# A change to a kernel

A Trainium2 kernel in Tile for eight cores. Each change is traced through the code before it is run; then its result is given, and at the end why.

## The inputs

From the reference program:

~~~python
kernel_name = 'mk_xattn_seq_d1_seqx_r4_661fa9'
~~~

The reference program's inputs, by name, type and shape, before any split over the cores:

~~~text
x: bfloat16 [32, 256, 256]
ctx_768: bfloat16 [32, 256, 192]
L0_xattn_Wq1: bfloat16 [256, 1024]
L0_xattn_Wk1: bfloat16 [256, 1024]
L0_xattn_Wv1: bfloat16 [256, 1024]
L0_xattn_Wo1: bfloat16 [1024, 256]
L0_xattn_bo1: bfloat16 [256]
L0_xattn_Wq2: bfloat16 [256, 1024]
L0_xattn_Wk2: bfloat16 [192, 1024]
L0_xattn_Wv2: bfloat16 [192, 1024]
L0_xattn_Wo2: bfloat16 [1024, 256]
L0_xattn_bo2: bfloat16 [256]
L0_xattn_Wp: bfloat16 [256, 2048]
L0_xattn_bp: bfloat16 [2048]
L0_xattn_W2: bfloat16 [1024, 256]
L0_xattn_b2: bfloat16 [256]
L0_xattn_g1: bfloat16 [256]
L0_xattn_be1: bfloat16 [256]
L0_xattn_g2: bfloat16 [256]
L0_xattn_be2: bfloat16 [256]
L0_xattn_g3: bfloat16 [256]
L0_xattn_be3: bfloat16 [256]
~~~

## The kernel

This version passes the check below.

~~~python
import concourse.bass as bass
from concourse import mybir
from concourse.libnrt import PhysicalAddress, get_dma_mask_from_physical, logical_to_physical_core_id
from concourse.masks import make_identity
ACT = mybir.ActivationFunctionType
ALU = mybir.AluOpType
F32 = mybir.dt.float32
BF = mybir.dt.bfloat16
NB = 4
H = 16
EPS = 1e-5
P = "L0_xattn_"
GROUPS = ((0, 1, 2), (3, 4, 5), (6, 7))
def input_shard_spec():
    c = ("core_a", "core_b", "hbm")
    return {"x": (c, None, None), "ctx_768": (c, None, None)}
def kernel(tc, ins, outs):
    nc = tc.nc
    out = outs[0]
    pe, act, dve, pool, sp = nc.tensor, nc.scalar, nc.vector, nc.gpsimd, nc.sync
    with (
        tc.sbuf_pool(name="const", bufs=1) as cp,
        tc.sbuf_pool(name="work", bufs=2) as wp,
        tc.sbuf_pool(name="att", bufs=2) as ap_,
    ):
        psum = {}
        with tc.block(name="main", schedule_with_timeline_sim=True):
            everyone = [list(range(8))]
            every = cp.tile([128, 8, NB, 512], BF, name="every")
            counts = cp.tile([128, 8], F32, name="counts")
            x_sb = cp.tile([128, NB, 2, 256], BF, name="x_sb")
            c_sb = cp.tile([128, NB, 2, 384], BF, name="c_sb")
            mine = x_sb
            def xload(b):
                sp.dma_start(out=x_sb[:, b], in_=ins["x"][b].rearrange("(t p) d -> p t d", p=128))
            def cload(b, eng=sp):
                eng.dma_start(out=c_sb[:, b, :, 0:192], in_=ins["ctx_768"][b].rearrange("(t p) d -> p t d", p=128))
            def cdup(b, eng):
                eng.tensor_copy(c_sb[:, b, :, 192:384], c_sb[:, b, :, 0:192])
            def wload(name, eng, kp=128, split=1, later=False):
                w = ins[P + name]
                K, N = w.shape
                t = cp.tile([kp, K // kp, N], BF, name="w_" + name)
                n = N // split
                def part(s):
                    eng.dma_start(out=t[:, :, s * n:(s + 1) * n],
                                  in_=w[:, s * n:(s + 1) * n].rearrange("(k p) n -> p k n", p=kp))
                if later:
                    return t, [lambda s=s: part(s) for s in range(split)]
                for s in range(split):
                    part(s)
                return t
            def halfload(name):
                w = ins[P + name]
                t = cp.tile([128, 3, w.shape[1]], BF, name="w_" + name)
                def first():
                    sp.dma_start(out=t[:, 0], in_=w[0:128])
                    sp.dma_start(out=t[0:64, 1], in_=w[128:192])
                def second():
                    sp.dma_start(out=t[64:128, 1], in_=w[0:64])
                    sp.dma_start(out=t[:, 2], in_=w[64:192])
                return t, first, second
            def colload(name, n, eng):
                t0 = cp.tile([128, n], BF, name="cb_" + name)
                with nc.allow_non_contiguous_dma(reason="tiny column vectors"):
                    eng.dma_start(out=t0[:], in_=ins[P + name][:].rearrange("(k p) -> p k", p=128))
                t = cp.tile([128, n], F32, name="cf_" + name)
                pool.tensor_copy(t[:], t0[:])
                return t
            def rowload(name, eng):
                t = cp.tile([128, 256], BF, name="rb_" + name)
                eng.dma_start(out=t[:], in_=ins[P + name][:].partition_broadcast(128))
                return t
            xload(0)
            cload(0, act)
            g1 = colload("g1", 2, sp)
            be1 = colload("be1", 2, act)
            ident = cp.tile([128, 128], BF, name="ident")
            zeros = cp.tile([128, 512], BF, name="zeros")
            dve.memset(zeros[:], 0.0)
            make_identity(nc, ident[:])
            mhalf = cp.tile([128, 2], F32, name="mhalf")
            dve.memset(mhalf[:], -0.5)
            cdup(0, dve)
            Wk2, step1, k2_rest = halfload("Wk2")
            step1()
            Wq1, q_halves = wload("Wq1", act, split=2, later=True)
            Wk1, k_halves = wload("Wk1", sp, split=2, later=True)
            for q_half, k_half in zip(q_halves, k_halves):
                q_half()
                k_half()
            Wv1 = wload("Wv1", act)
            xload(1)
            Wv2, step1, step2 = halfload("Wv2")
            step1()
            step2()
            k2_rest()
            Wo1 = wload("Wo1", sp)
            bo1 = rowload("bo1", sp)
            g2, be2 = colload("g2", 2, sp), colload("be2", 2, sp)
            Wq2 = wload("Wq2", sp)
            xload(2)
            cload(1)
            bo2 = rowload("bo2", sp)
            Wo2 = wload("Wo2", sp)
            g3, be3 = colload("g3", 2, sp), colload("be3", 2, sp)
            xload(3)
            cload(2)
            cload(3)
            Wp = wload("Wp", sp)
            W2 = wload("W2", sp)
            bp = colload("bp", 16, sp)
            b2 = rowload("b2", sp)
            x1s = {}
            xb = cp.tile([128, NB, 2, 256], F32, name="xb")
            x2b = xb
            h3T = cp.tile([128, 2, NB * 256], BF, name="h3T")
            att_in, oTs = {}, {}
            rcs = cp.tile([128, NB, 2, 8, 4], F32, name="rcs")
            def evac(o, i, who):
                if who[0] == "a":
                    act.copy(o, i)
                else:
                    dve.tensor_copy(o, i)
            with tc.psum_pool(name="ps", bufs=1) as ps, tc.manual_schedule(engines={mybir.EngineType.PE}):
                def fill(dt=F32):
                    return psum["fill"](dt)
                psum["fill"] = lambda dt: ps.tile([128, 512 if dt == F32 else 1024], dt, name="f", tag="f", bufs=4)
                def ln_stats(src):
                    mv = wp.tile([128, 2, 2], F32, name="mv", bufs=4)
                    for t in range(2):
                        st = wp.tile([128, 6], F32, name="st", bufs=4)
                        dve.bn_stats(st[:], src[:, t])
                        dve.bn_aggr(mv[:, t], st[:])
                    ve = wp.tile([128, 2], F32, name="ve", bufs=4)
                    rs = wp.tile([128, 2], F32, name="rs", bufs=4)
                    pool.tensor_scalar_add(ve[:], mv[:, :, 1], EPS)
                    pool.tensor_tensor(rs[:], ve[:], mhalf[:], ALU.pow)
                    h = wp.tile([128, 2, 256], BF, name="h", bufs=4)
                    for t in range(2):
                        dve.tensor_scalar(h[:, t], src[:, t], mv[:, t, 0:1], rs[:, t:t + 1], ALU.subtract, ALU.mult)
                    return h
                def ln_T(h, g, be, hT, col0):
                    pt = fill(BF)
                    for k in range(2):
                        for t in range(2):
                            c0 = k * 256 + t * 128
                            pe.transpose(pt[:, c0:c0 + 128], h[:, t, k * 128:(k + 1) * 128], ident[:])
                    for k in range(2):
                        dve.tensor_scalar(hT[:, k, col0:col0 + 256], pt[:, k * 256:(k + 1) * 256],
                                          g[:, k:k + 1], be[:, k:k + 1], ALU.mult, ALU.add)
                def projT(W, rhs, dst):
                    def one(j, who):
                        pt = fill()
                        for m in range(2):
                            mm = 2 * j + m
                            for k in range(2):
                                pe.matmul(pt[:, m * 256:(m + 1) * 256], W[:, k, mm * 128:(mm + 1) * 128], rhs[:, k],
                                          start=(k == 0), stop=(k == 1))
                        evac(dst[:, 2 * j:2 * j + 2].rearrange("p a b -> p (a b)"), pt[:], who)
                    return [(0.525, lambda who, j=j: one(j, who)) for j in range(4)]
                def projV(W, lhs, dst):
                    def one(t, half, who):
                        pt = fill()
                        for k in range(2):
                            pe.matmul(pt[:], lhs[:, k, t * 128:(t + 1) * 128], W[:, k, half * 512:(half + 1) * 512],
                                      start=(k == 0), stop=(k == 1))
                        evac(dst[:, t, half * 8:half * 8 + 8, 0:64], pt[:].rearrange("p (h d) -> p h d", d=64), who)
                    return [(0.525, lambda who, t=t, half=half: one(t, half, who)) for half in range(2) for t in range(2)]
                def halves(W, s, g):
                    return W[64 * g:64 * g + 64, s]
                def evac2(outs, pts, who):
                    for o, pt, e in zip(outs, pts, who):
                        evac(o, pt, e)
                def projT2(W, cT, dst):
                    def one(j, who):
                        pts = [fill(), fill()]
                        for m in range(2):
                            for s in range(3):
                                for g in range(2):
                                    mm = 4 * j + 2 * g + m
                                    pe.matmul(pts[g][:, m * 256:(m + 1) * 256], halves(W, s, g)[:, mm * 128:(mm + 1) * 128],
                                              halves(cT, s, g), start=(s == 0), stop=(s == 2))
                        evac2([dst[:, 4 * j + 2 * g:4 * j + 2 * g + 2].rearrange("p a b -> p (a b)") for g in range(2)],
                              [pt[:] for pt in pts], who)
                    return [(0.79, lambda who, j=j: one(j, who)) for j in range(2)]
                def projV2(W, cT, dst):
                    def one(half, who):
                        pts = [fill(), fill()]
                        for s in range(3):
                            for g in range(2):
                                pe.matmul(pts[g][:], halves(cT, s, g)[:, g * 128:(g + 1) * 128],
                                          halves(W, s, g)[:, half * 512:(half + 1) * 512], start=(s == 0), stop=(s == 2))
                        evac2([dst[:, g, half * 8:half * 8 + 8, 0:64] for g in range(2)],
                              [pt[:].rearrange("p (h d) -> p h d", d=64) for pt in pts], who)
                    return [(0.79, lambda who, half=half: one(half, who)) for half in range(2)]
                def projT2_first(W, cT, dst):
                    def one(j, who):
                        pt = fill()
                        for m in range(2):
                            mm = 2 * j + m
                            pe.matmul(pt[:, m * 256:(m + 1) * 256], W[:, 0, mm * 128:(mm + 1) * 128], cT[:, 0], start=True, stop=False)
                            pe.matmul(pt[:, m * 256:(m + 1) * 256], W[0:64, 1, mm * 128:(mm + 1) * 128], cT[0:64, 1], start=False, stop=True)
                        evac(dst[:, 2 * j:2 * j + 2].rearrange("p a b -> p (a b)"), pt[:], who)
                    return [(0.525, lambda who, j=j: one(j, who)) for j in range(4)]
                def ctx_T(c, cT):
                    pt = fill(BF)
                    for t in range(2):
                        for s in range(3):
                            c0 = s * 256 + t * 128
                            pe.transpose(pt[:, c0:c0 + 128], c[:, t, s * 128:(s + 1) * 128], ident[:])
                    dve.tensor_copy(cT[:].rearrange("p a b -> p (a b)"), pt[:, 0:768])
                def newV(name):
                    V = ap_.tile([128, 2, H, 65], BF, name=name)
                    pool.memset(V[:, :, :, 64:65], 1.0)
                    return V
                def stA(b):
                    h = ln_stats(x_sb[:, b])
                    pool.tensor_tensor(xb[:, b, 0], x_sb[:, b, 0], bo1[:], ALU.add)
                    pool.tensor_tensor(xb[:, b, 1], x_sb[:, b, 1], bo1[:], ALU.add)
                    hT = wp.tile([128, 2, 256], BF, name="hT")
                    qT = ap_.tile([128, 8, 256], BF, name="qT")
                    kT = ap_.tile([128, 8, 256], BF, name="kT")
                    V = newV("V")
                    att_in[b, 1] = (qT, kT, V)
                    qs, ks, vs = projT(Wq1, hT, qT), projT(Wk1, hT, kT), projV(Wv1, hT, V)
                    return [(0.26, lambda who: ln_T(h, g1, be1, hT, 0))] + qs + ks + vs
                def stKV2(b):
                    cT = wp.tile([128, 3, 256], BF, name="cT")
                    qT = ap_.tile([128, 8, 256], BF, name="qT2")
                    kT = ap_.tile([128, 8, 256], BF, name="kT2")
                    V = newV("V2")
                    att_in[b, 2] = (qT, kT, V)
                    if b:
                        cdup(b, pool)
                    ks = projT2(Wk2, cT, kT) if b else projT2_first(Wk2, cT, kT)
                    return [(0.4, lambda who: ctx_T(c_sb[:, b], cT))] + ks + projV2(Wv2, cT, V)
                def oproj(oT, Wo, qt, resid, dst):
                    pt = fill()
                    for c in range(8):
                        pe.matmul(pt[:, 0:256], oT[:, c, qt * 128:(qt + 1) * 128], Wo[:, c], start=(c == 0), stop=(c == 7))
                    dve.tensor_tensor(dst[:, qt], pt[:, 0:256], resid[:, qt], ALU.add)
                def stO1(b, hs):
                    x1 = wp.tile([128, 2, 256], F32, name="x1", bufs=3)
                    def o(qt):
                        oproj(oTs[b, 1], Wo1, qt, xb[:, b], x1)
                        if qt == 1:
                            hs["h"] = ln_stats(x1)
                            x1b = wp.tile([128, 2, 256], F32, name="x1b", bufs=3)
                            for t in range(2):
                                pool.tensor_tensor(x1b[:, t], x1[:, t], bo2[:], ALU.add)
                            x1s[b] = x1b
                    return [(1.05, lambda who: o(0)), (1.05, lambda who: o(1))]
                def stQ2(b, hs):
                    h2T = wp.tile([128, 2, 256], BF, name="h2T")
                    return [(0.26, lambda who: ln_T(hs["h"], g2, be2, h2T, 0))] + projT(Wq2, h2T, att_in[b, 2][0])
                def stO2(b, hs):
                    x2 = wp.tile([128, 2, 256], F32, name="x2")
                    def stats():
                        hs["h"] = ln_stats(x2)
                        for t in range(2):
                            pool.tensor_tensor(x2b[:, b, t], x2[:, t], b2[:], ALU.add)
                    def o(qt):
                        oproj(oTs[b, 2], Wo2, qt, x1s[b], x2)
                        if qt == 1 and b != 2:
                            stats()
                    hs["stats"] = stats
                    return [(1.05, lambda who: o(0)), (1.05, lambda who: o(1)),
                            (0.26, lambda who: ln_T(hs["h"], g3, be3, h3T, b * 256))]
                def du_S(b, layer, j):
                    qT, kT, V = att_in[b, layer]
                    Es = []
                    Ss = [ps.tile([128, 2, 2, 256], F32, name="s", tag="s", bufs=2) for _ in range(2)]
                    for i, S in enumerate(Ss):
                        p = 2 * j + i
                        for kt in range(2):
                            for h in range(2):
                                pe.matmul(S[:, h, kt], kT[64 * h:64 * h + 64, p, kt * 128:(kt + 1) * 128],
                                          qT[64 * h:64 * h + 64, p], start=True, stop=True)
                    for S in Ss:
                        E = ap_.tile([128, 2, 2, 256], BF, name="E", bufs=4)
                        act.activation(E[:].rearrange("p h k q -> p (h k q)"), S[:].rearrange("p h k q -> p (h k q)"),
                                       ACT.Exp, scale=0.125)
                        Es.append(E)
                    return Es
                def du_PV(b, layer, p, E):
                    V = att_in[b, layer][2]
                    pv = ps.tile([128, 512], F32, name="pv", tag="f", bufs=4)
                    for qt in range(2):
                        for h in range(2):
                            c0 = (2 * qt + h) * 65
                            for kt in range(2):
                                pe.matmul(pv[:, c0:c0 + 65], E[:, h, kt, qt * 128:(qt + 1) * 128], V[:, kt, 2 * p + h],
                                          start=(kt == 0), stop=(kt == 1))
                    v3 = pv[:, 0:260].rearrange("p (a d) -> p a d", d=65)
                    rc = rcs[:, b, layer - 1, p]
                    dve.reciprocal(rc, v3[:, :, 64])
                    o = ap_.tile([128, 2, 128], BF, name="o", bufs=4)
                    dve.tensor_tensor(o[:].rearrange("p q (h d) -> p (q h) d", d=64), v3[:, :, 0:64],
                                      rc.unsqueeze(2).broadcast_to([128, 4, 64]), ALU.mult)
                    return o
                def du_T(units):
                    tt = fill(BF)
                    for i, (b, layer, p, o) in enumerate(units):
                        for qt in range(2):
                            pe.transpose(tt[:, i * 256 + qt * 128:i * 256 + (qt + 1) * 128], o[:, qt], ident[:])
                    b, layer, p, _ = units[0]
                    if p == 0:
                        oTs[b, layer] = ap_.tile([128, 8, 256], BF, name="oT", bufs=3)
                    dve.tensor_copy(oTs[b, layer][:, p:p + 2].rearrange("p a b -> p (a b)"), tt[:, 0:512])
                load = {"a": 0.0, "v": 0.0}
                def run(item, who=None):
                    cost, f, kind = item
                    if kind == "k":
                        load["a"] += 0.48
                        load["v"] += 0.6
                        f("va")
                        return
                    if kind != "e":
                        f("v")
                        load["v"] += {"t": 0.6, "c": 0.4, "o": 0.7}[kind]
                        return
                    who = who or min("av", key=lambda e: load[e])
                    load[who] += 0.48 if who == "a" else 0.6
                    f(who)
                SLOTS = [(0, 1), (1, 1), (0, 2), (2, 1), (1, 2), (3, 1), (2, 2), (3, 2)]
                start = {k: 4 * i for i, k in enumerate(SLOTS)}
                todo = []
                def add(release, deadline, units, kind, get):
                    todo.append([release, deadline, len(todo), units, kind, get])
                issued = set()
                lazy, hs3 = {}, {}
                def part(key, make, i):
                    def get():
                        if key not in lazy:
                            lazy[key] = make()
                        return lazy[key][i]
                    get.key, get.first = key, i == 0
                    return get
                def proj_deadlines(s):
                    return [s - 1.6, s - 0.6, s + 0.4, s + 1.4], [s, s, s + 2, s + 2]
                for b in range(NB):
                    s1, s2 = start[b, 1], start[b, 2]
                    mk = lambda b=b: stA(b)
                    r1 = start[b - 2, 1] + 5 if b >= 2 else -9
                    dk, dv = proj_deadlines(s1)
                    add(r1 - 1, s1 - 2 if b else -5, 0.5, "t", part(("A", b), mk, 0))
                    for j in range(4):
                        first = b == 0 and j == 0
                        add(r1, -3 if first else dk[j], 1, "e", part(("A", b), mk, 1 + j))
                        add(r1, -2 if first else dk[j], 1, "e", part(("A", b), mk, 5 + j))
                        add(r1, dv[j], 1, "e", part(("A", b), mk, 9 + j))
                    mk = lambda b=b: stKV2(b)
                    r2 = start[b - 2, 2] + 5 if b >= 2 else -9
                    dk, dv = proj_deadlines(s2)
                    early = b == 0
                    add(r2 - 1, -6 if early else s2 - 3, 0.8, "c", part(("K", b), mk, 0))
                    for j in range(4 if early else 0):
                        add(r2, (-4, -4, -2.5, dk[3])[j], 1, "e", part(("K", b), mk, 1 + j))
                    for j in range(2):
                        if not early:
                            add(r2, s2 + (-2, 0)[j], 1.5, "k", part(("K", b), mk, 1 + j))
                        add(r2, s2 + (-1, 1)[j], 1.5, "k", part(("K", b), mk, (5 if early else 3) + j))
                    hs = {}
                    mo = lambda b=b, hs=hs: stO1(b, hs)
                    mq = lambda b=b, hs=hs, kv=part(("K", b), lambda b=b: stKV2(b), 0): kv() and stQ2(b, hs)
                    add(s1 + 5, max(s1 + 5, s2 - 5), 2, "o", part(("O", b), mo, 0))
                    add(s1 + 5, max(s1 + 5, s2 - 5), 2, "o", part(("O", b), mo, 1))
                    add(s1 + 6, max(s1 + 6, s2 - 3), 0.5, "t", part(("Q", b), mq, 0))
                    for j in range(4):
                        add(s1 + 7, s2 + j - 2.6, 1, "e", part(("Q", b), mq, 1 + j))
                    hs = hs3[b] = {}
                    mp = lambda b=b, hs=hs: stO2(b, hs)
                    add(s2 + 5, (s2 + 12 if b else s2 + 11), 2, "o", part(("P", b), mp, 0))
                    add(s2 + 5, (s2 + 13 if b else s2 + 11), 2, "o", part(("P", b), mp, 1))
                    add(s2 + 8, s2 + 13, 0.5, "t", part(("P", b), mp, 2))
                order = {"A": 0, "K": 0, "Q": 0, "O": 0, "P": 0}
                def pick(i, budget):
                    got = []
                    while True:
                        paired = any(t[4] == "k" for t in got)
                        ready = sorted((t for t in todo if t[0] <= i and (t[4] not in "ek" or t[5].key in issued)
                                        and not (paired and t[4] == "k")), key=lambda t: (t[1], t[2]))
                        if not ready or (ready[0][1] > i and sum(t[3] for t in got) + ready[0][3] > budget + 0.3):
                            break
                        todo.remove(ready[0])
                        got.append(ready[0])
                    return got
                def fills_for(i, last):
                    units = sum(t[3] for t in todo if t[0] <= last)
                    got = pick(i, units / (last + 1 - i))
                    rank = {"k": 3, "e": 0, "o": 1, "c": 2, "t": 2}
                    got.sort(key=lambda t: rank[t[4]])
                    return [(t[3], t[5], t[4]) for t in got]
                def issue(t, who=None):
                    cost, get, kind = t
                    issued.add(get.key)
                    run((cost, get()[1], kind), who)
                pend = {}
                def du(spec, fills):
                    fills = list(fills)
                    for e in load:
                        load[e] = max(0.0, load[e] - 3.9)
                    Es = du_S(*spec) if spec else None
                    if Es:
                        load["a"] += 1.85
                    first = [f for f in fills if f[2] == "e"]
                    def one(who):
                        if first:
                            f = first.pop(0)
                            fills.remove(f)
                            issue(f, who)
                        elif any(f[2] == "g" for f in fills):
                            f = next(f for f in fills if f[2] == "g")
                            fills.remove(f)
                            f[1]()
                    if "T" in pend:
                        du_T(pend.pop("T"))
                        load["v"] += 0.35
                    one("v")
                    prev = pend.pop("E", None)
                    Ts = []
                    if prev:
                        pb, pl, pj, pE = prev
                        for k in range(2):
                            Ts.append((pb, pl, 2 * pj + k, du_PV(pb, pl, 2 * pj + k, pE[k])))
                            load["v"] += 0.45
                    for f in fills:
                        if f[2] == "g":
                            f[1]()
                        else:
                            issue(f)
                    if Ts:
                        pend["T"] = Ts
                    if Es:
                        pend["E"] = (*spec, Es)
                warm = fill()
                for _ in range(9):
                    pe.matmul(warm[:], zeros[:, 0:128], zeros[:], start=True, stop=True)
                stA0 = part(("A", 0), lambda: stA(0), 0)
                stA0()
                pre = sorted((t for t in todo if t[1] < -1.7), key=lambda t: (t[1], t[2]))
                for t in pre:
                    todo.remove(t)
                    issue((t[3], t[5], t[4]))
                n_du = 4 * len(SLOTS)
                for i, (b, layer) in enumerate(SLOTS):
                    for j in range(4):
                        ff = fills_for(4 * i + j, n_du - 1)
                        print('DU', 4*i+j, [(f[1].key, f[2]) for f in ff])
                        du((b, layer, j), ff)
                def geglu(fT, t0, n, lo, ms=range(8), between=()):
                    rhs = [h3T[:, k, t0:t0 + n] for k in range(2)]
                    for m in ms:
                        pg, pa = psum["s"]()[:, 0].rearrange("p k q -> p (k q)"), psum["fill"](F32)
                        for half, pt in ((1, pg), (0, pa)):
                            mm = m + 8 * half
                            for k in range(2):
                                pe.matmul(pt[:, 0:n], Wp[:, k, mm * 128:(mm + 1) * 128], rhs[k],
                                          start=(k == 0), stop=(k == 1))
                        ge = wp.tile([128, 512], BF, name="ge", bufs=3)
                        act.activation(ge[:, 0:n], pg[:, 0:n], ACT.Gelu, bias=bp[:, 8 + m:9 + m])
                        dve.scalar_tensor_tensor(fT[m // 4][:, m % 4, lo:lo + n], pa[:, 0:n], bp[:, m:m + 1], ge[:, 0:n], ALU.add, ALU.mult)
                        for f in between[m:m + 1]:
                            f()
                def down(b, fT, lo, tiles=(0, 1)):
                    py = []
                    def step(i):
                        if i == 0:
                            py.append(psum["fill"](F32))
                        pt, n = py[0], len(tiles)
                        for k in range(i * n, i * n + n):
                            t, c = tiles[k // 8], k % 8
                            pe.matmul(pt[:, t * 256:t * 256 + 256], fT[c // 4][:, c % 4, lo + t * 128:lo + t * 128 + 128], W2[:, c],
                                      start=(c == 0), stop=(c == 7))
                        if i == 7:
                            w = slice(tiles[0] * 256, tiles[-1] * 256 + 256)
                            dve.tensor_tensor(mine[:, b].rearrange("p t d -> p (t d)")[:, w], pt[:, w],
                                              x2b[:, b].rearrange("p t d -> p (t d)")[:, w], ALU.add)
                    return [lambda i=i: step(i) for i in range(8)]
                def run_all(steps):
                    for f in steps:
                        f()
                def newf():
                    return [ap_.tile([128, 4, 512], BF, name="f" + tag, tag=tag) for tag in ("qT", "kT")]
                def rest_of_geglu(fT, ln=None):
                    run_all(down(0, fT, 0))
                    d = down(1, fT, 256)
                    geglu(fT, 512, 256, 0, range(4), d)
                    if ln:
                        ln("v")
                    geglu(fT, 512, 256, 0, range(4, 8), d)
                    geglu(fT, 768, 128, 256, range(8), down(2, fT, 0))
                    geglu(fT, 896, 128, 384, range(8), down(3, fT, 256, (0,)))
                    run_all(down(3, fT, 256, (1,)))
                psum["s"] = lambda: ps.tile([128, 2, 2, 256], F32, name="s", tag="s", bufs=2)
                fT = newf()
                gq = [(2, lambda m=m: geglu(fT, 0, 512, 0, m), "g") for m in ((0, 1), (2, 3), (4, 5), (6, 7))]
                left = {b: [t[5]()[1] for t in sorted(todo, key=lambda t: t[2]) if t[5].key[1] == b] for b in range(NB)}
                for b in range(NB - 1):
                    for f in left[b][:-1]:
                        f("v")
                du(None, gq[:1])
                gq[1][1]()
                du_T(pend.pop("T"))
                hs3[2]["stats"]()
                gq[2][1]()
                for f in left[3][:2]:
                    f("v")
                ok = wp.tile([128, 512], BF, name="ge", bufs=3)[:, 0:256]
                cnt = wp.tile([128, 1], F32, name="cnt", bufs=1)
                ones = cp.tile([128, 1], F32, name="ones")
                flag = wp.tile([1, 1], mybir.dt.int32, name="flag", bufs=1)
                rflat = rcs[:].rearrange("p a b c d -> p (a b c d)")
                pool.memset(ones[:], 1.0)
                dve.tensor_scalar(ok, rflat, 1e-20, None, ALU.is_ge)
                dve.scalar_tensor_tensor(ok, rflat, 1e20, ok, ALU.is_le, ALU.mult, accum_out=cnt[:])
                with tc.collective(replica_groups=everyone, shared_outs=[counts[:]], sems=1) as c1:
                    c1.remote_dma_broadcast_einops(counts[:].unsqueeze(2), cnt[:], remote_sem=c1.sems[0], repeat="R p f -> S p R f")
                    c1.wait_inc(c1.sems[0], 16, acquire=[counts[:]])
                    gq[3][1]()
                    for b in range(NB - 1):
                        for f in left[b][-1:]:
                            f("v")
                    pf = fill()
                    total = wp.tile([1, 1], F32, name="total", bufs=1)
                    rest_of_geglu(fT, left[3][2])
                    pe.matmul(pf[0:1, 0:8], ones[:], counts[:], start=True, stop=True)
                    dve.reduce_sum(total[:], pf[0:1, 0:8], axis=mybir.AxisListType.X)
                    dve.tensor_copy(flag[:], total[:])
        PIECES = [(0, 0, 512), (1, 0, 512), (2, 0, 512), (3, 0, 256), (3, 256, 512)]
        def store(b, lo, hi, first):
            o4 = out.rearrange("(r b) (t p) d -> b t p r d", b=NB, p=128)
            for t in range(lo // 256, hi // 256):
                sp.dma_start(out=o4[b, t][:, first:], in_=every[:, first:, b, t * 256:(t + 1) * 256])
        def gather(cc):
            for arm in tc.SwitchCoreId([mybir.EngineType.Pool, mybir.EngineType.SP]):
                r = arm.logical % 8
                phys = [logical_to_physical_core_id(arm.logical - r + q, arm.node_id_4) for q in range(8)]
                to = PhysicalAddress.from_phys(phys[0], node_id=arm.node_id_4)
                masks = [get_dma_mask_from_physical(q, to.phys) for q in phys]
                if r == 0:
                    cc.wait_entry_barrier(synchronizes=[every[:]])
                own = out.rearrange("(r b) (t p) d -> r b p t d", b=NB, p=128)[0]
                for sem, (b, lo, hi) in zip(cc.sems, PIECES):
                    if r:
                        cc.remote_dma(every[:, r, b, lo:hi], mine[:, b].rearrange("p t d -> p (t d)")[:, lo:hi],
                                      remote_sem=sem, pid=to.pnc, routing_id=to.rid, dma_engine_mask=masks[r])
                    else:
                        if lo == 0:
                            sp.dma_start(out=own[b], in_=mine[:, b])
                        cc.wait_inc(sem, sum(m.bit_count() for m in masks[1:]), acquire=[every[:, 1:, b, lo:hi]])
                        store(b, lo, hi, 1)
        def safe_attention(hq, Wq, qT, kT, V, keys):
            for c, f in projT(Wq, hq, qT) + keys:
                f("vv")
            oT = ap_.tile([128, 8, 256], BF, name="oT", bufs=3)
            for p in range(8):
                for qt in range(2):
                    o = ap_.tile([128, 2, 128], BF, name="o", bufs=4)
                    for h in range(2):
                        r = slice(64 * h, 64 * h + 64)
                        S = psum["s"]()[:, 0].rearrange("p k q -> p (k q)")
                        pe.matmul(S[:, 0:256], qT[r, p, qt * 128:(qt + 1) * 128], kT[r, p], start=True, stop=True)
                        nm = wp.tile([128, 2], F32, name="nm", bufs=2)
                        dve.reduce_max(nm[:, 0:1], S[:, 0:256], axis=mybir.AxisListType.X)
                        dve.tensor_scalar(nm[:, 1:2], nm[:, 0:1], -0.125, None, ALU.mult)
                        E = ap_.tile([128, 2, 2, 256], BF, name="E", bufs=4)
                        e, eT = E[:, 0, 0], E[:, 0, 1]
                        act.activation(e, S[:, 0:256], ACT.Exp, scale=0.125, bias=nm[:, 1:2])
                        pt = fill(BF)
                        for kt in range(2):
                            pe.transpose(pt[:, kt * 128:(kt + 1) * 128], e[:, kt * 128:(kt + 1) * 128], ident[:])
                        dve.tensor_copy(eT, pt[:, 0:256])
                        pv = fill()
                        for kt in range(2):
                            pe.matmul(pv[:, 0:65], eT[:, kt * 128:(kt + 1) * 128], V[:, kt, 2 * p + h],
                                      start=(kt == 0), stop=(kt == 1))
                        rc = wp.tile([128, 2], F32, name="rc", bufs=2)
                        dve.reciprocal(rc[:, 0:1], pv[:, 64:65])
                        dve.tensor_scalar(o[:, 0, 64 * h:64 * h + 64], pv[:, 0:64], rc[:, 0:1], None, ALU.mult)
                    pt = fill(BF)
                    pe.transpose(pt[:, 0:128], o[:, 0], ident[:])
                    dve.tensor_copy(oT[:, p, qt * 128:(qt + 1) * 128], pt[:, 0:128])
            return oT
        def safe_batch(b):
            xf = wp.tile([128, 2, 256], BF, name="h", bufs=4)
            cf = c_sb[:, 0]
            sp.dma_start(out=xf[:], in_=ins["x"][bass.ds(b, 1)].rearrange("o (t p) d -> p (o t) d", p=128))
            for c0 in (0, 192):
                sp.dma_start(out=cf[:, :, c0:c0 + 192], in_=ins["ctx_768"][bass.ds(b, 1)].rearrange("o (t p) d -> p (o t) d", p=128))
            qT = ap_.tile([128, 8, 256], BF, name="qT")
            kT = ap_.tile([128, 8, 256], BF, name="kT")
            hT = wp.tile([128, 2, 256], BF, name="hT")
            ln_T(ln_stats(xf), g1, be1, hT, 0)
            V = newV("V")
            oT = safe_attention(hT, Wq1, qT, kT, V, projT(Wk1, hT, kT) + projV(Wv1, hT, V))
            x1 = wp.tile([128, 2, 256], F32, name="x1", bufs=3)
            xr = wp.tile([128, 2, 256], F32, name="x1b", bufs=3)
            for t in range(2):
                dve.tensor_tensor(xr[:, t], xf[:, t], bo1[:], ALU.add)
                oproj(oT, Wo1, t, xr, x1)
            hT = wp.tile([128, 2, 256], BF, name="hT")
            ln_T(ln_stats(x1), g2, be2, hT, 0)
            cT = wp.tile([128, 3, 256], BF, name="cT")
            ctx_T(cf, cT)
            V = newV("V")
            oT = safe_attention(hT, Wq2, qT, kT, V, projT2(Wk2, cT, kT) + projV2(Wv2, cT, V))
            x2 = wp.tile([128, 2, 256], F32, name="x2")
            xr = wp.tile([128, 2, 256], F32, name="x1b", bufs=3)
            for t in range(2):
                dve.tensor_tensor(xr[:, t], x1[:, t], bo2[:], ALU.add)
                oproj(oT, Wo2, t, xr, x2)
            hT = wp.tile([128, 2, 256], BF, name="hT")
            ln_T(ln_stats(x2), g3, be3, hT, 0)
            dve.tensor_copy(h3T[:, :, bass.ds(b * 256, 256)], hT[:])
            xr = wp.tile([128, 2, 256], F32, name="x1b", bufs=3)
            for t in range(2):
                dve.tensor_tensor(xr[:, t], x2[:, t], b2[:], ALU.add)
            dve.tensor_copy(x2b[:, bass.ds(b, 1)].rearrange("p o a b -> p (o a) b"), xr[:])
        with tc.collective(replica_groups=everyone, shared_outs=[every[:]], sems=len(PIECES)) as cc:
            gather(cc)
        good = nc.values_load(flag[0:1, 0:1], min_val=0, max_val=262144,
                              skip_runtime_bounds_check_because="a count of at most 262144 table entries")
        with tc.If(good != 262144), tc.psum_pool(name="ps3", bufs=1) as ps:
            psum["s"] = lambda: ps.tile([128, 2, 2, 256], F32, name="s", tag="s", bufs=2)
            psum["fill"] = lambda dt: ps.tile([128, 512 if dt == F32 else 1024], dt, name="f", tag="f", bufs=4)
            with tc.For_i(0, NB, 1) as b:
                safe_batch(b)
            fT = newf()
            geglu(fT, 0, 512, 0)
            rest_of_geglu(fT)
            with tc.collective(replica_groups=everyone, shared_outs=[every[:]], sems=1, stream="retry") as c2:
                inc = c2.remote_dma_broadcast_einops(
                    every[:].rearrange("p r b f -> p r (b f)"), mine[:].rearrange("p b t d -> p (b t d)"),
                    remote_sem=c2.sems[0], repeat="R p f -> S p R f")
                c2.wait_inc(c2.sems[0], inc, acquire=[every[:]])
            for b in range(NB):
                store(b, 0, 512, 0)
~~~

## The check

Each version is built for the chip and then run in the instruction-level simulator with its race detector on. The run must end, and the outputs must be finite and agree with the reference within bounds. A version can fail by a data race, a semaphore race, a deadlock, NaN or inf, wrong values, a read of memory that it has not written, or a refusal by the build. The simulator fills memory that was never written with NaN and refuses most reads of bytes that still belong to an earlier tile. Tile gives a tile its slot at its first write; tiles of one tag take their slots in the order in which the code first writes them, while other ready work may be reordered; a deadlock over slots is found when the kernel is built.

## Change 1, to the kernel above

~~~diff
--- before.py
+++ after.py
@@ -126,6 +126,7 @@
                 def fill(dt=F32):
                     return psum["fill"](dt)
                 psum["fill"] = lambda dt: ps.tile([128, 512 if dt == F32 else 1024], dt, name="f", tag="f", bufs=4)
+                psum["s"] = lambda: ps.tile([128, 2, 2, 256], F32, name="s", tag="s", bufs=2)
                 def ln_stats(src):
                     mv = wp.tile([128, 2, 2], F32, name="mv", bufs=4)
                     for t in range(2):
@@ -167,6 +168,9 @@
                                       start=(k == 0), stop=(k == 1))
                         evac(dst[:, t, half * 8:half * 8 + 8, 0:64], pt[:].rearrange("p (h d) -> p h d", d=64), who)
                     return [(0.525, lambda who, t=t, half=half: one(t, half, who)) for half in range(2) for t in range(2)]
+                def pair():
+                    s = psum["s"]()
+                    return [s[:, g].rearrange("p k q -> p (k q)") for g in range(2)]
                 def halves(W, s, g):
                     return W[64 * g:64 * g + 64, s]
                 def evac2(outs, pts, who):
@@ -174,7 +178,7 @@
                         evac(o, pt, e)
                 def projT2(W, cT, dst):
                     def one(j, who):
-                        pts = [fill(), fill()]
+                        pts = pair()
                         for m in range(2):
                             for s in range(3):
                                 for g in range(2):
@@ -182,17 +186,17 @@
                                     pe.matmul(pts[g][:, m * 256:(m + 1) * 256], halves(W, s, g)[:, mm * 128:(mm + 1) * 128],
                                               halves(cT, s, g), start=(s == 0), stop=(s == 2))
                         evac2([dst[:, 4 * j + 2 * g:4 * j + 2 * g + 2].rearrange("p a b -> p (a b)") for g in range(2)],
-                              [pt[:] for pt in pts], who)
+                              pts, who)
                     return [(0.79, lambda who, j=j: one(j, who)) for j in range(2)]
                 def projV2(W, cT, dst):
                     def one(half, who):
-                        pts = [fill(), fill()]
+                        pts = pair()
                         for s in range(3):
                             for g in range(2):
                                 pe.matmul(pts[g][:], halves(cT, s, g)[:, g * 128:(g + 1) * 128],
                                           halves(W, s, g)[:, half * 512:(half + 1) * 512], start=(s == 0), stop=(s == 2))
                         evac2([dst[:, g, half * 8:half * 8 + 8, 0:64] for g in range(2)],
-                              [pt[:].rearrange("p (h d) -> p h d", d=64) for pt in pts], who)
+                              [pt.rearrange("p (h d) -> p h d", d=64) for pt in pts], who)
                     return [(0.79, lambda who, half=half: one(half, who)) for half in range(2)]
                 def projT2_first(W, cT, dst):
                     def one(j, who):
@@ -318,17 +322,17 @@
                         return
                     if kind != "e":
                         f("v")
-                        load["v"] += {"t": 0.6, "c": 0.4, "o": 0.7}[kind]
+                        load["v"] += {"t": 0.7, "c": 0.9, "o": 1.2}[kind]
                         return
                     who = who or min("av", key=lambda e: load[e])
                     load[who] += 0.48 if who == "a" else 0.6
                     f(who)
-                SLOTS = [(0, 1), (1, 1), (0, 2), (2, 1), (1, 2), (3, 1), (2, 2), (3, 2)]
+                SLOTS = [(0, 1), (1, 1), (0, 2), (2, 1), (3, 1), (1, 2), (2, 2), (3, 2)]
                 start = {k: 4 * i for i, k in enumerate(SLOTS)}
                 todo = []
                 def add(release, deadline, units, kind, get):
                     todo.append([release, deadline, len(todo), units, kind, get])
-                issued = set()
+                issued = {}
                 lazy, hs3 = {}, {}
                 def part(key, make, i):
                     def get():
@@ -371,15 +375,18 @@
                         add(s1 + 7, s2 + j - 2.6, 1, "e", part(("Q", b), mq, 1 + j))
                     hs = hs3[b] = {}
                     mp = lambda b=b, hs=hs: stO2(b, hs)
-                    add(s2 + 5, (s2 + 12 if b else s2 + 11), 2, "o", part(("P", b), mp, 0))
-                    add(s2 + 5, (s2 + 13 if b else s2 + 11), 2, "o", part(("P", b), mp, 1))
-                    add(s2 + 8, s2 + 13, 0.5, "t", part(("P", b), mp, 2))
+                    add(s2 + 5, (s2 + 7 if b else 18), 2, "o", part(("P", b), mp, 0))
+                    add(s2 + 5, (s2 + 8 if b else 19), 2, "o", part(("P", b), mp, 1))
+                    add(s2 + 8, s2 + 10, 0.5, "t", part(("P", b), mp, 2))
                 order = {"A": 0, "K": 0, "Q": 0, "O": 0, "P": 0}
+                now = [-9]
+                def settled(t, i):
+                    return t[4] != "t" or t[5].key[0] == "A" or issued.get(("O" if t[5].key[0] == "Q" else "P", t[5].key[1]), 99) <= i - (1 if t[5].key == ("Q", 0) else 2)
                 def pick(i, budget):
                     got = []
                     while True:
                         paired = any(t[4] == "k" for t in got)
-                        ready = sorted((t for t in todo if t[0] <= i and (t[4] not in "ek" or t[5].key in issued)
+                        ready = sorted((t for t in todo if t[0] <= i and (t[4] not in "ek" or t[5].key in issued) and settled(t, i)
                                         and not (paired and t[4] == "k")), key=lambda t: (t[1], t[2]))
                         if not ready or (ready[0][1] > i and sum(t[3] for t in got) + ready[0][3] > budget + 0.3):
                             break
@@ -394,7 +401,7 @@
                     return [(t[3], t[5], t[4]) for t in got]
                 def issue(t, who=None):
                     cost, get, kind = t
-                    issued.add(get.key)
+                    issued[get.key] = now[0]
                     run((cost, get()[1], kind), who)
                 pend = {}
                 def du(spec, fills):
@@ -446,6 +453,7 @@
                 n_du = 4 * len(SLOTS)
                 for i, (b, layer) in enumerate(SLOTS):
                     for j in range(4):
+                        now[0] = 4 * i + j
                         ff = fills_for(4 * i + j, n_du - 1)
                         print('DU', 4*i+j, [(f[1].key, f[2]) for f in ff])
                         du((b, layer, j), ff)
@@ -493,7 +501,6 @@
                     geglu(fT, 768, 128, 256, range(8), down(2, fT, 0))
                     geglu(fT, 896, 128, 384, range(8), down(3, fT, 256, (0,)))
                     run_all(down(3, fT, 256, (1,)))
-                psum["s"] = lambda: ps.tile([128, 2, 2, 256], F32, name="s", tag="s", bufs=2)
                 fT = newf()
                 gq = [(2, lambda m=m: geglu(fT, 0, 512, 0, m), "g") for m in ((0, 1), (2, 3), (4, 5), (6, 7))]
                 left = {b: [t[5]()[1] for t in sorted(todo, key=lambda t: t[2]) if t[5].key[1] == b] for b in range(NB)}
~~~

### Trace

1. Hunks in order.
 - `psum["s"]` is set at the top of the PSUM block instead of before `fT = newf()`. Same tag "s", `bufs=2`, 4 KiB per partition.
 - `pair()` returns two [128, 512] fp32 views of one "s" tile.
 - `projT2` and `projV2` write into `pair()` instead of two "f" tiles; `evac2` gets the views.
 - Load weights for kinds t, c and o change (evacuation engine choice only).
 - `SLOTS` swaps (1,2) and (3,1): start[3,1]=16, start[1,2]=20.
 - `issued` becomes a dict of step numbers; `now` holds the step.
 - P deadlines are earlier; `settled` delays the Q and P transposes.
 - `now[0]` is set in the loop.

2. PSUM layout. "f" is 4 x 2 KiB and "s" is 2 x 4 KiB, 16 KiB in all, unchanged. `s[:, g]` is 2x256 fp32 = 2 KiB, one bank. In `projT2`, g=0 uses rows 0-63 and g=1 rows 64-127, two row tiles that may run together. The PSUM page of the Trainium skill says different row tiles may not access one bank at the same time. Here pts[0] is bank 0 of the tile and pts[1] bank 1, so they never share one. Within a bank, m=0 finishes its three matmuls before m=1 sends `start`, so a cleared bit harms no open group.

3. Evacuation. Kind "k" calls `f("va")`: DVE reads bank 0 and ACT reads bank 1, after their writers by Tile's dependencies. Every column is written: two 256-column halves in `projT2`, 512 in `projV2`. A one-letter `who` would truncate the zip; the tail's `f("v")` must therefore meet no k item. K3's last deadline is 29, below 31, so all k items are issued in the loop. The fallback passes "vv" after setting its own `psum["s"]`.

4. Can the "s" tag lock up? One step writes S1, S2, then at most one pair (`paired`). The pair takes S1's slot after its exp; the next S1 takes S2's slot; the next S2 needs the pair evacuated. Those evacuations depend on nothing later on PE. E has four buffers and PV of the previous step comes before the pair. No cycle.

5. New order, layer 1 tiles (`bufs=2`). A3 reuses A1's slots; A1's last S is at step 7 and PV at 8; `r1` = 4+5 = 9, its first item at 8 in the loop after PV. A2 reuses A0's from 4/5; A0's last PV is at 4. Layer 2: K2 from 12/13 (last PV of (0,2) is at 12); K3 from 24/25 (last PV of (1,2) is at 24).

6. Suspicion: for b=0 the P deadlines are 18 and 19, while the transpose has `s2 + 10` = 18. It sorts before the second `o`, and `settled` sees only the latest P issue, possibly the first. If the transpose is picked without `o(1)`, `hs["h"]` is missing and the build raises KeyError. This needs the picks by hand.

7. Units released by 31: b0 27, b1 32.3, b2 31.8, b3 27.8; 118.9 at step 0, limit 118.9/32+0.3 = 4.02. Picks:
 - 0: 4; 1: 4; 2: 2.5 (a further 1.5 makes 4.0 against 3.997); 3: 4; 4: 4; 5: O0 twice; 6: 4.5 with Q0's transpose; 7: 3.5; 8: 3.5; 9: 2.0 (O1 would make 4.0 against 3.991).
 - 10 to 12: 4 each from A2. 13: A3 14.4 twice and O1 first; 14: O1 second, A3 15.4 twice. 62.9 remain.
 - 15: limit 62.9/17+0.3 is 4.0 up to rounding, so 3 or 4 units of A3.
 - 16: K1's c, Q1's transpose (O1 at 14, 14 ≤ 14), one or two A3 items; P0's first `o` does not fit (5.3 in one case, and in the other the break comes at 17.4).
 - 17: the rest of 17.4 and P0 `o(0)`: 3 or 4 units, limits 4.007 and 4.073. Both branches leave 52.6.

8. So P0's `o(0)` is at 17. At 18 the transpose needs an issue at or before 16: refused. At 19 it is settled, and `o(1)` has deadline 19, hence is forced in the same step. `rank` puts "o" at 1 and "t" at 2, so `o(1)` runs `stats()` before the transpose lambda reads `hs["h"]`. The suspicion closes on `got.sort(key=lambda t: rank[t[4]])`. For P1 the deadlines are 27, 28, 30, ordered properly; Q transposes sort after both O items.

9. Readiness of operands. Q0: O at 5, transpose 6 (5 ≤ 5), projections 7, 7, 8, 8; S of (0,2) begins at 8 with j=0. Q1: 17, 19, 19 or 20, 20 for S at 20 to 23: deadlines 17.4, 18.4, 19.4, 20.4 give 17, 19, 20, 20. Q2: O2 at 19, transpose 21, then 22, 22, 24, 25 for S at 24 to 27. Q3: O3 at 23, transpose 25 (after step 24, so `kv()` cannot claim V2 early), projections from 26 for S from 28.
 K deadlines form one per step: K1 18-21, K2 22-25, K3 26-29, so `paired` makes none late. K3's first half comes at 26 before S at 28; its V half at 27 before PV at 29.
 A3: q/k at 13 to 17 before S at 16 to 19; V halves at 15 and 18, before PV at 17 and 19.

10. Rings of three. oT is first written at 2, 6, 10, 14, 18, 22, 26, 30 for the new order. (2,1) at 14 needs O0 (5); (3,1) at 18 needs O1 (14); (1,2) at 22 needs P0 (19); (2,2) at 26 needs O2 (19); (3,2) at 30 needs O3 (23). x1b of O3 at 23 needs P0's reads (19). Each release precedes on the in-order PE queue. The four h slots hold at most the pending O and P norms.

11. Tail. P1 may end in the loop; slicing an empty `left` is safe. P2's transpose is released at 32, so it always remains as the last item of `left[2]`; `left[2][:-1]` holds any missing `o`, and `hs3[2]["stats"]()` follows. P3 (release 33) leaves exactly three. `stO2` writes `xb` after O read the same batch. `geglu` still finds `psum["s"]`, set earlier in the same pool.

12. Weighing. No fault found. The riskiest new access is `hs["h"]` in P0's transpose, saved by the rank sort at step 19; next is the shared "s" tile, safe by its separate banks. The forecast is a pass, with residual risk in the hand-run picks.

Verdict before the run: it passes the check (chance of passing: 85 in 100).

### Result

The version passed the check.

## Why change 1 passed

A near version read memory that it had not written, or went out of bounds:

~~~text
concourse.bass_interp.WorkerFailure: Worker process crashed during simulation: 1 (exit code 1), 2 (exit code 1), 3 (exit code 1), 4 (exit code 1), 5 (exit code 1), 6 (exit code 1), 7 (exit code 1), 8 (exit code 1)
Worker 1 raised RuntimeError: Attempt to read data for sbuf tensor qT2_228 (id: 54) accessed memory that's uninitialized
(The other workers' errors are in this exception's `raised`, and on stderr.)
~~~

From that version to this one:

~~~diff
--- before.py
+++ after.py
@@ -376,11 +376,11 @@
                     hs = hs3[b] = {}
                     mp = lambda b=b, hs=hs: stO2(b, hs)
-                    add(s2 + 5, (s2 + 12 if b else s2 + 11), 2, "o", part(("P", b), mp, 0))
-                    add(s2 + 5, (s2 + 13 if b else s2 + 11), 2, "o", part(("P", b), mp, 1))
-                    add(s2 + 8, s2 + 13, 0.5, "t", part(("P", b), mp, 2))
+                    add(s2 + 5, (s2 + 7 if b else 18), 2, "o", part(("P", b), mp, 0))
+                    add(s2 + 5, (s2 + 8 if b else 19), 2, "o", part(("P", b), mp, 1))
+                    add(s2 + 8, s2 + 10, 0.5, "t", part(("P", b), mp, 2))
                 order = {"A": 0, "K": 0, "Q": 0, "O": 0, "P": 0}
                 now = [-9]
                 def settled(t, i):
-                    return t[4] != "t" or t[5].key[0] == "A" or issued.get(("O" if t[5].key[0] == "Q" else "P", t[5].key[1]), 99) <= i - 2
+                    return t[4] != "t" or t[5].key[0] == "A" or issued.get(("O" if t[5].key[0] == "Q" else "P", t[5].key[1]), 99) <= i - (1 if t[5].key == ("Q", 0) else 2)
                 def pick(i, budget):
                     got = []
~~~

The tightest point is batch 0's second-layer query. By the code, O0 has release and deadline 5, so both `o` items run at step 5. S of (0, 2) starts at step 8, and `du` calls `du_S` before the fills, so `qT2` blocks 0 and 1 must be written by step 7. `pick` also admits an "e" item only once its key is in `issued`, which happens after picking, so the projections come at least one step after Q0's transpose.

The exception `i - (1 if t[5].key == ("Q", 0) else 2)` lets the transpose go at 6, since 5 <= 5. Q0's first two projections, with deadlines 5.4 and 6.4, then follow at 7, and the other two at 8.

The near version required `i - 2` for Q0 as well. Its transpose could come no earlier than 7 and its projections no earlier than 8, behind the S matmuls that read `qT`. The message names `qT2_228` as uninitialized. The name carries no batch, but by this count batch 0's is the only `qT2` tile read before it is written: Q1, Q2 and Q3 have slack under `i - 2`.

The P deadlines, which also differ, have no part in this fault: no P item is released before step 13, and the unit sum does not use deadlines. The new ones also hold: P0's `o(0)` runs at 17, `o(1)` and the transpose both at 19, with `rank` placing "o" before "t".

The trace in hindsight. The forecast was right. Step 9 decided it: "O at 5, transpose 6 (5 ≤ 5), projections 7, 7, 8, 8" recounts correctly and is exactly the point where the near version broke, though step 12 ranked P0's `hs["h"]` as riskier. The picks of step 7, recounted, agree, including 118.9 units and 52.6 left after step 17; only its "one or two A3 items" at step 16 is loose, since it is two in either case.

One false step: 10, "The four h slots hold at most the pending O and P norms". `stA` calls `ln_stats` too, so A's norms take slots of the same tag; A2's and A3's are both made at step 9. Each is transposed in the issue that makes it, so the conclusion stands.

The pass settles that no item comes too late for its reader and that the slots do not lock up; it does not confirm each hand-run pick, and it settles nothing about row tiles on a chip.

To carry over. When a build-time scheduler gains a minimum gap between producer and consumer items, run the whole chain to its first reader in step numbers, counting the extra step where an item becomes eligible only after its predecessor was issued. Start with the batch that has the least slack, here Q0 before step 8.
